# A change to a kernel

A Trainium2 kernel in raw Bass. Each change is traced through the code before it is run; then its result is given, and at the end why.

## The inputs

From the reference program:

~~~python
kernel_name = 'mk_conv_seq_d4_conv_nchw1024_r4_b827c9'
~~~

The reference program's inputs, by name, type and shape:

~~~text
x: float32 [1, 256, 32, 32]
L0_conv_mask: float32 [1, 4, 8, 8]
L0_conv_w1: float32 [64, 64, 1, 1]
L0_conv_w2: float32 [64, 16, 3, 3]
L0_conv_w3: float32 [256, 16, 1, 1]
L1_conv_w1: float32 [64, 256, 1, 1]
L1_conv_gn1_scale: float32 [64]
L1_conv_gn1_bias: float32 [64]
L1_conv_w_off: float32 [27, 64, 3, 3]
L1_conv_b_off: float32 [27]
L1_conv_w2: float32 [64, 64, 3, 3]
L1_conv_gn2_scale: float32 [64]
L1_conv_gn2_bias: float32 [64]
L1_conv_w3: float32 [256, 64, 1, 1]
L1_conv_gn3_scale: float32 [256]
L1_conv_gn3_bias: float32 [256]
L2_conv_w1: float32 [64, 256, 1, 1]
L2_conv_b1: float32 [64]
L2_conv_w_off: float32 [18, 64, 3, 3]
L2_conv_b_off: float32 [18]
L2_conv_w2: float32 [64, 64, 3, 3]
L2_conv_b2: float32 [64]
L2_conv_w3: float32 [256, 64, 1, 1]
L2_conv_b3: float32 [256]
L3_conv_theta_w: float32 [16, 256]
L3_conv_theta_b: float32 [16]
L3_conv_phi_w: float32 [16, 256]
L3_conv_phi_b: float32 [16]
L3_conv_g_w: float32 [16, 256]
L3_conv_g_b: float32 [16]
L3_conv_w_w: float32 [256, 16]
L3_conv_w_b: float32 [256]
L3_conv_bn_gamma: float32 [256]
L3_conv_bn_beta: float32 [256]
~~~

## The kernel

This version passes the check below. Parts that the changes do not touch are left out, as marked.

~~~python
from contextlib import ExitStack
import concourse.bass as bass
from concourse import mybir
F32 = mybir.dt.float32
F32R = mybir.dt.float32r
I32 = mybir.dt.int32
ALU = mybir.AluOpType
ACT = mybir.ActivationFunctionType
P = 128
C = 256
CT = C // P
H = W = 32
N = H * W
HALF = N // 2
TILES = N // P
ROWS = P // W
HID = 64
TAPS = 9
DENSE = 3
GTAPS = TAPS - DENSE
PAIRS = GTAPS // 2
CHUNKS = DENSE * TILES
PARTS = [(0, 4), (4, GTAPS)]
# ... lines 24 to 34 left out
CORNERS = 4
PATCH = CORNERS * HID
PW = W + 2
GROUPS0 = 4
G0 = HID // GROUPS0
D = 16
# ... lines 41 to 53 stand in the diff
B_C1 = 0
B_FT = [1, 0]
B_TPG = [1, 0]
B_OM = 2
B_ST = [2, 3]
B_SMALL = 3
B_OFF = 4
B_V = 0
B_V2 = 7
B_D = [4, 5]
B_Y = 6
# ... lines 65 to 67 left out
def conv_chain(nc, x_in, first_in, second_in, wb_in, out):
    with ExitStack() as ctx:
        def sb(name, shape, dt=F32):
            return ctx.enter_context(nc.sbuf_tensor(name, shape, dt))
        def sem(name):
            return ctx.enter_context(nc.semaphore(name))
# ... lines 74 to 80 left out
        fld = {}
# ... lines 82 to 86 left out
        ident = fld["ident"]
        mask_x = sb("mask_x", [HID, 8, W])
        mask = sb("mask", [P, N])
        w1bd = sb("w1bd", [P, CT, GROUPS0, G0])
        w2s = sb("w2s", [P, TAPS, 2, HID], F32R)
# ... lines 92 to 121 stand in the diff
        near_x = sb("near_x", [P, N])
        w2bd = (near_x[:, 0:TAPS * HID]
                .rearrange("p (t g o) -> p t g o", t=TAPS, g=GROUPS0))
        hat_x = sb("hat_x", [P, DENSE, N])
        mod_x = m0
        near_y = sb("near_y", [P, HRING, N])
        S_own = sb("S", [P, N])
        S = [S_own[:], x0[:, 0, :], x0[:, 1, :], mask[:]]
# ... lines 130 to 137 left out
        zeros = sb("zeros", [P, P])
# ... lines 139 to 145 left out
        ps = ctx.enter_context(nc.psum_tensor("ps", [P, 8, 512], F32))
# ... lines 147 to 154 left out
        s_low = sem("s_low")
        s_d = sem("s_d")
        s_c1 = [sem(f"s_c1_{b}") for b in range(3)]
# ... lines 158 to 164 stand in the diff
        s_c2 = [sem(f"s_c2_{b}") for b in range(3)]
        s_hid = [sem(f"s_hid{b}") for b in range(3)]
        s_c3 = [sem(f"s_c3_{b}") for b in range(3)]
# ... lines 168 to 173 left out
        s_pow = sem("s_pow")
        s_sb = sem("s_sb")
        s_tr = sem("s_tr")
# ... lines 177 to 183 stand in the diff
        s_gw = sem("s_gw")
        s_ga = sem("s_ga")
# ... lines 186 to 192 stand in the diff
        s_free = [sem(f"s_free{n}") for n in range(len(B_D))]
        s_y = sem("s_y")
        s_nx = sem("s_nx")
        s_hx = sem("s_hx")
        s_hxm = sem("s_hxm")
        s_ny = sem("s_ny")
# ... lines 199 to 210 left out
        def half(ap, h):
            return ap[:, h * HALF:(h + 1) * HALF]
# ... lines 213 to 216 left out
        def as_rows(ap):
            return ap.rearrange("p (y x) -> p y x", x=W)
        def quarter(m, h):
            return ps[:, B_C3 + 2 * m + h, :]
        def chunks_at(u):
            return range(sum(BESIDE[:u]), sum(BESIDE[:u + 1]))
# ... lines 223 to 228 stand in the diff
        order = [(b, i, axis, h) for b in range(2) for i in range(DENSE)
                 for axis in range(0, 3 - b, 2) for h in range(2)]
        def turn(*which):
            return order.index(which) % len(B_D), order.index(which) // len(B_D)
        def table_rows(tab, part):
            rows = tab.rearrange("r s e -> (r s) e").rearrange("(t p) e -> p t e", p=P)
# ... lines 235 to 254 left out
        def _(pool):
            pool.memset(zeros[:], 0.0).then_inc(s_zero, 1)
            pool.memset(split[:].bitcast(F32), 0.0).then_inc(s_const, 1)
            for b in range(2):
                pool.memset(offw[b][:].bitcast(F32), 0.0).then_inc(s_const, 1)
            pool.memset(feat[:, N:], 0.0).then_inc(s_const, 1)
# ... lines 261 to 266 left out
            def gathers(b):
                pool.wait_ge(s_tab[b], 32)
                for t in range(TILES):
                    done = b * TILES + t
                    if t % (TILES // 2) == 0:
                        pool.wait_ge(s_idx, 2 * b + t // (TILES // 2) + 1)
# ... lines 273 to 279 stand in the diff
                        ).then_inc(s_gather[b][t][int(k >= PARTS[1][0])], 16)
            power(1, P, 1)
# ... lines 282 to 287 left out
        def _(dve):
            steps = [0]
            bias_steps = [0]
            def then(ins):
                steps[0] += 1
                ins.then_inc(s_d, 1)
                dve.wait_ge(s_d, steps[0])
            def channel_stats(p, m, parts):
                for i in range(m):
                    then(dve.bn_aggr(mv[0:p, i, :], st[0:p, i, 0:parts, :].rearrange("p a b -> p (a b)")))
                for i in range(m):
                    ins = dve.scalar_tensor_tensor(out=mv[0:p, i, 1:2], in0=mv[0:p, i, 0:1],
                                                   scalar=mv[0:p, i, 0:1], in1=mv[0:p, i, 1:2],
                                                   op0=ALU.mult, op1=ALU.add)
                    ins.then_inc(s_mv, 1) if i == m - 1 else then(ins)
            def scale_bias(norm, p, m, mean, gamma, beta):
# ... lines 304 to 306 left out
                for i in range(m):
                    dve.scalar_tensor_tensor(out=nb[0:p, i:i + 1], in0=nb[0:p, i:i + 1],
                                             scalar=sc[0:p, i:i + 1], in1=beta[:, i:i + 1],
                                             op0=ALU.mult, op1=ALU.add).then_inc(s_sb, 1)
                bias_steps[0] += m
                dve.wait_ge(s_sb, bias_steps[0])
            def group_norm(norm, p, m, gamma, beta):
# ... lines 314 to 320 left out
                dve.tensor_scalar(var[0:p, 0:m], var[0:p, 0:m], -1.0, EPS, ALU.mult,
                                  ALU.add).then_inc(s_var, 1)
# ... lines 323 to 326 left out
            dve.tensor_tensor(w1bd[:], w1c[:, :, None, :].to_broadcast([P, CT, GROUPS0, G0]),
                              w1m[:, :, :, None].to_broadcast([P, CT, GROUPS0, G0]),
                              ALU.mult).then_inc(s_wbd, 1)
# ... lines 330 to 339 left out
            dve.tensor_tensor(w2s[:, :, 1], w2, w2s[:, :, 0].bitcast(F32),
                              ALU.subtract).then_inc(s_wbd, 1)
            dve.tensor_tensor(w3bd[:], fld["w3c"][:, None, :].to_broadcast([P, GROUPS0, HID]),
                              fld["w3m"][:, :, None].to_broadcast([P, GROUPS0, HID]),
                              ALU.mult).then_inc(s_wbd, 1)
            dve.wait_ge(s_const, 6)
            for h in range(2):
# ... lines 347 to 349 left out
                dve.scalar_tensor_tensor(out=half(m0[0:HID], h), in0=half(m0[0:HID], h), scalar=0.0,
                                         in1=half(mask[0:HID], h), op0=ALU.max,
                                         op1=ALU.mult).then_inc(s_masked, 1)
            dve.wait_ge(s_masked, 2)
            for h in range(2):
                dve.wait_ge(s_hi[0], h + 1)
                dve.tensor_tensor(split[HID:P, half_rows(h), 1:1 + W], as_rows(half(m0[0:HID], h)),
# ... lines 357 to 380 stand in the diff
                dve.wait_ge(s_low, h + 1)
                then(dve.tensor_tensor(half(m0[0:HID], h), ps[0:HID, B_OM + h, :],
                                       half(m0[0:HID], h), ALU.add))
                dve.scalar_tensor_tensor(out=hid[0][side(h)], in0=half(m0[0:HID], h), scalar=0.0,
                                         in1=half(mask[0:HID], h), op0=ALU.max,
                                         op1=ALU.mult).then_inc(s_hid[0], 1)
# ... lines 387 to 392 left out
            def split_image(b):
                for h in range(2):
                    rows = slice(1 + h * H // 2, 1 + (h + 1) * H // 2)
# ... lines 396 to 400 left out
                    dve.tensor_tensor(split[HID:P, rows, 1:1 + W], src, hi.bitcast(F32),
                                      ALU.subtract).then_inc(s_lo[b], 1)
            def weigh(b):
                dve.wait_ge(s_V, 3 * b + 3)
                dve.tensor_scalar(V2[:].rearrange("p t e -> p (t e)"), ps[:, B_V2, :], -1.0, None,
                                  ALU.mult).then_inc(s_weigh, 1)
                dve.tensor_reduce(VS[:, 2], ps[:, B_V2, :].rearrange("p (t e) -> p e t", e=HID),
                                  mybir.AxisListType.X, ALU.add).then_inc(s_weigh, 1)
                dve.tensor_scalar(V[:].rearrange("p t d e -> p (t d e)"),
                                  ps[:, B_V:B_V + 2, :].rearrange("p h n -> p (h n)"), -1.0, None,
                                  ALU.mult).then_inc(s_weigh, 1)
                dve.tensor_reduce(VS[:, 0:2].rearrange("p d e -> p (d e)"),
# ... lines 413 to 468 stand in the diff
                dve.wait_ge(s_hx, i + 1)
                for h in range(2):
                    n, count = turn(0, i, 2, h)
                    dve.wait_ge(s_free[n], count + 1)
                dve.tensor_tensor(hat_x[:, i], hat_x[:, i], mod_x[:], ALU.mult).then_inc(s_hxm, 1)
                dve.wait_ge(s_hxm, i + 1)
            def taps_and_corners(b):
                def product(c):
                    cd = b * CHUNKS + c
                    if c % TILES == 0:
                        if b == 0:
                            modulate(c // TILES)
                        else:
                            dve.wait_ge(s_hx, DENSE + c // TILES + 1)
                    dve.wait_ge(s_ny, cd + 1)
                    if cd >= SRING:
                        dve.wait_ge(s_dense, cd - SRING + 1)
                    dve.scalar_tensor_tensor(out=S[cd % SRING], in0=near_y[:, cd % HRING], scalar=1.0,
                                             in1=hat_x[:, c // TILES], op0=ALU.min,
                                             op1=ALU.mult).then_inc(s_S, 1)
                for u in range(UNITS):
                    chunks = list(chunks_at(u + 1))
# ... lines 491 to 497 stand in the diff
                    dve.tensor_tensor(
                        GW[:, :, k0:k1].rearrange("p c k e -> p k c e"),
                        G[:, (b * TILES + t) % RING, k0:k1].rearrange("p k (c e) -> p k c e", e=HID),
                        w.rearrange("p (k c) -> p k c", c=CORNERS)[:, :, :, None]
                        .to_broadcast([P, k1 - k0, CORNERS, HID]), ALU.mult).then_inc(s_gw, 1)
# ... lines 503 to 505 left out
                    dve.tensor_tensor(GA[:, :, k0:k1], GW[:, 0:2, k0:k1], GW[:, 2:4, k0:k1],
                                      ALU.add).then_inc(s_ga, 1)
# ... lines 508 to 512 left out
                    dve.tensor_tensor(GS[:, t % 2, k0:k1], GA[:, 0, k0:k1], GA[:, 1, k0:k1],
                                      ALU.add).then_inc(s_gs, 1)
# ... lines 515 to 530 left out
            for h, m in QUARTERS:
                dve.scalar_tensor_tensor(out=half(x2[:, m, :], h), in0=quarter(m, h),
                                         scalar=sc[:, m:m + 1], in1=half(x1[:, m, :], h),
                                         op0=ALU.mult, op1=ALU.add).then_inc(s_t[1], 1)
# ... lines 535 to 537 left out
            for q, (h, m) in enumerate(LAST_QUARTERS):
                if m:
                    dve.wait_ge(s_c3[2], q + 1)
                    dve.tensor_scalar(half(x3[:, m, :], h), quarter(m, h), fld["b2b3"][:, m:m + 1], 0.0,
                                      ALU.add, ALU.max).then_inc(s_xd[2], 1)
            for h in range(2):
                dve.wait_ge(s_pgm, h + 1)
                tiles = slice(h * TILES // 2, (h + 1) * TILES // 2)
# ... lines 546 to 552 left out
            dve.tensor_copy(at_w[0:D, :], ps[0:D, B_SMALL, 0:C]).then_inc(s_at, 1)
# ... lines 554 to 558 left out
            dve.tensor_scalar(var[:], mv[:, :, 1], EPS, None, ALU.add).then_inc(s_var, 1)
            scale_bias(4, P, CT, mv[:, :, 0], fld["bns"], fld["bnb"])
            for h in range(2):
                dve.scalar_tensor_tensor(out=half(yo[:, 1, :], h), in0=quarter(1, h),
                                         scalar=sc[:, 1:2], in1=half(x3[:, 1, :], h),
                                         op0=ALU.mult, op1=ALU.add).then_inc(s_finD, 1)
                dve.wait_ge(s_finA, h + 1)
                dve.tensor_tensor(half(yo[:, 0, :], h), half(yo[:, 0, :], h), half(x3[:, 0, :], h),
                                  ALU.add).then_inc(s_yo[0], 1)
        @block.scalar
        def _(act):
# ... lines 570 to 577 left out
            for h in range(2):
                act.wait_ge(s_c2[0], h + 1)
                act.activation(half(m0[0:HID], h), ps[HID:P, B_OM + h, :], ACT.Copy).then_inc(s_low, 1)
# ... lines 581 to 584 left out
            def features(b, scale, bias):
                act.wait_ge(s_c1[b], 1)
                for h in range(2):
                    act.activation(half(feat, h), ps[side(h), B_C1, :], ACT.Relu,
                                   scale=1.0 if scale is None else scale[side(h), 0:1],
                                   bias=bias[side(h), 0:1]).then_inc(s_pad[b], 1)
            def sampling(b):
# ... lines 592 to 594 left out
                for h in range(2):
                    act.wait_ge(s_omc, 2 * b + h + 1)
                    act.activation(half(om_sb, h), ps[0:2 * SLOT, B_OFF + h, :],
                                   ACT.Copy).then_inc(s_omA, 1)
                for h in range(2):
                    act.wait_ge(s_omA, 2 * b + h + 1)
# ... lines 601 to 611 stand in the diff
                done = b * DENSE + i
                if b:
                    act.wait_ge(s_S, (i + 1) * TILES)
                if done:
                    act.wait_ge(s_hx, done)
                for h in range(2):
# ... lines 618 to 624 stand in the diff
                act.activation(hat_x[:, i], near_x[:], ACT.Relu, scale=-1.0, bias=1.0).then_inc(s_hx, 1)
            def prepare_modulation(b, i):
                if i:
                    act.wait_ge(s_hxm, i)
# ... lines 629 to 636 stand in the diff
                        prepare_x(b, i)
                    if axis == 2:
                        prepare_modulation(b, i)
            def chunk(b, c):
                cd = b * CHUNKS + c
                if c % TILES == 0:
                    act.wait_ge(s_y, 2 * (b * DENSE + c // TILES + 1))
# ... lines 644 to 650 stand in the diff
                               bias=fld["b2b2"][side(h)]).then_inc(s_hid[2], 1)
            def result(h):
                act.wait_ge(s_c3[2], LAST_QUARTERS.index((h, 0)) + 1)
                act.activation(half(x3[:, 0, :], h), quarter(0, h), ACT.Relu,
                               bias=fld["b2b3"][:, 0:1]).then_inc(s_xa[2], 1)
            def phi_g(h):
# ... lines 657 to 663 stand in the diff
                        chunk(b, c)
                    if u == UNITS - 1 and b:
                        hidden(0)
                    t, part = divmod(u, len(PARTS))
                    act.wait_ge(s_st, b * UNITS + u + 1)
                    q = PART_PAIRS[part]
# ... lines 670 to 677 left out
            act.activation(hid[1][:], ps[:, B_C1, :], ACT.Relu,
                           scale=sc[:, 0:1], bias=nb[:, 0:1]).then_inc(s_hid[1], 2)
            for q, (h, m) in enumerate(QUARTERS):
                act.wait_ge(s_t[1], q + 1)
                act.activation(half(x2[:, m, :], h), half(x2[:, m, :], h), ACT.Relu,
                               bias=nb[:, m:m + 1]).then_inc(s_xd[1] if h else s_xa[1], 1)
# ... lines 684 to 691 left out
            for h in range(2):
                act.activation(half(th[0:D], h), ps[0:D, B_TPG[h], :], ACT.Identity,
                               bias=fld["thb"][0:D]).then_inc(s_th, 1)
            act.wait_ge(s_sb, 1 + 1 + CT + CT)
            for h in range(2):
                act.activation(half(yo[:, 0, :], h), quarter(0, h), ACT.Identity,
                               scale=sc[:, 0:1], bias=nb[:, 0:1]).then_inc(s_finA, 1)
                act.wait_ge(s_finD, h + 1)
                act.activation(half(yo[:, 1, :], h), half(yo[:, 1, :], h), ACT.Identity,
                               bias=nb[:, 1:2]).then_inc(s_yo[1], 1)
        @block.tensor
        def _(pe):
# ... lines 704 to 706 left out
            def conv1(b, weights, src, ready):
                for t in range(CT):
                    for h in range(2):
                        pe.wait_ge(ready[h], t + 1)
                        mm = pe.matmul(ps[side(h), B_C1, :], weights[:, t, :], half(src[:, t, :], h),
                                       start=(t == 0), stop=(t == CT - 1))
                mm.then_inc(s_c1[b], 1)
# ... lines 714 to 727 left out
            def features(b):
                for t in range(TILES):
                    for side in range(2):
# ... lines 731 to 736 left out
                        tr = pe.transpose(ps[:, B_FT[t // (TILES // 2)], at:at + HID],
                                          feat[:, first_col:first_col + P], ident[0:HID, 0:HID])
                    if t % (TILES // 2) == TILES // 2 - 1:
                        tr.then_inc(s_tr, 1)
                keep_clock(7, IDLE[10 + b])
                pe.wait_ge(s_offw, b + 1)
# ... lines 743 to 764 stand in the diff
                pe.matmul(quarter(m, h), fld["b2w3"][side(h), m * P:(m + 1) * P], hid[2][side(h)],
                          start=False, stop=True).then_inc(s_c3[2], 1)
            def deform(b, weights, dense_weights):
                w = weights.rearrange("p (q o) -> p q o", o=HID)
                for h in range(2):
                    pe.wait_ge(s_ftA if h else s_ftD, b + 1)
                    for t in range(4):
                        mm = pe.matmul(ps[:, B_V + h, t * P:(t + 1) * P],
                                       feat[:, (4 * h + t) * P:(4 * h + t + 1) * P],
                                       dense_weights[0:HID, 0:2 * HID], start=True, stop=True)
                    mm.then_inc(s_V, 1)
                if b:
                    pe.wait_ge(s_ny, CHUNKS)
                for t in range(TILES):
                    mm = pe.matmul(ps[:, B_V2, t * HID:(t + 1) * HID], feat[:, t * P:(t + 1) * P],
                                   dense_weights[0:HID, 2 * HID:], start=True, stop=True)
                mm.then_inc(s_V, 1)
                def positions(u):
                    for i, axis in prepared_at(u, b):
                        for h in range(2):
                            if axis == 1:
                                dst, full = ps[:, B_Y + h, :], s_y
                                if b + i:
                                    pe.wait_ge(s_ny, b * CHUNKS + i * TILES)
                                if i == 0:
                                    pe.wait_ge(s_weigh, 4 * b + 2)
                            else:
                                n, count = turn(b, i, axis, h)
                                dst, full = ps[:, B_D[n], :], s_full[n]
# ... lines 794 to 806 stand in the diff
                    i, t = divmod(c, TILES)
                    if t == 0:
# ... lines 809 to 813 left out
                    for h in range(2):
                        mm = pe.matmul(ps[side(h), B_C1, :], V2[:, t, :] if i == 2 else V[:, t, i, :],
                                       half(S[(b * CHUNKS + c) % SRING], h), start=False,
                                       stop=(c == CHUNKS - 1 and h == 0))
                        if c == CHUNKS - 1 and h == 0:
                            mm.then_inc(s_c2[b + 1], 1)
                    mm.then_inc(s_dense, 1)
                def pairs(u):
                    return PART_PAIRS[u % 2]
                def contract(u):
                    t = u // len(PARTS)
                    pe.wait_ge(s_sT, b * UNITS + u + 1)
                    for q in pairs(u):
                        mm = pe.matmul(ps[side(t // 4), B_C1, t % 4 * P:(t % 4 + 1) * P], w[:, q, :],
                                       sT[:, t % 2, q], start=False, stop=(u == UNITS - 1 and q == PAIRS - 1))
# ... lines 829 to 835 stand in the diff
                    i = u - (UNITS - len(RESIDUAL))
                    return QUARTERS[sum(RESIDUAL[:i]):sum(RESIDUAL[:i + 1])] if i >= 0 else []
                for u in range(UNITS):
# ... lines 839 to 842 left out
                    t, part = divmod(u, len(PARTS))
# ... lines 844 to 852 left out
                    for q in pairs(u):
                        mm = pe.transpose(ps[:, B_ST[part], q % 2 * P:(q % 2 + 1) * P],
                                          GS[:, t % 2, 2 * q:2 * q + 2, :].rearrange("p k e -> p (k e)"), ident)
                    mm.then_inc(s_st, 1)
# ... lines 857 to 864 left out
            def theta_phi_g(h):
                first = [m for half_of, m in LAST_QUARTERS if half_of == h]
                for i in first:
                    pe.wait_ge(s_xd[2] if i else s_xa[2], h + 1)
                    mm = pe.matmul(ps[0:4 * D, B_TPG[h], :], tpgw[:, i, :], half(x3[:, i, :], h),
                                   start=(i == first[0]), stop=(i == first[-1]))
                mm.then_inc(s_tpg, 1)
# ... lines 872 to 881 left out
            for t in range(CT):
                pe.wait_ge(s_x[t], 16)
                for h in range(2):
                    mm = pe.matmul(ps[0:HID, B_C1 + h, :], w1bd[:, t].rearrange("p g o -> p (g o)"),
# ... lines 886 to 890 left out
            for h in range(2):
                for k in range(TAPS):
# ... lines 893 to 895 left out
                    mm = pe.matmul(ps[:, B_OM + h, :], w2s[:, k].rearrange("p s o -> p (s o)"),
# ... lines 897 to 929 left out
            for t in range(TILES):
                mm = pe.matmul(ps[0:D, B_SMALL, 0:D], pg[:, t, D:2 * D], pg[:, t, 0:D],
                               start=(t == 0), stop=(t == TILES - 1))
            mm.then_inc(s_mtm, 1)
            keep_clock(7, IDLE[15])
            pe.wait_ge(s_mt, 1)
            pe.matmul(ps[0:D, B_SMALL, 0:C], mt[:], fld["www"][0:D], start=True, stop=True).then_inc(s_atm, 1)
# ... lines 937 to 943 left out
def constants():
    import numpy as np
    p = np.arange(P)
    w1m = np.zeros((P, CT, GROUPS0), np.float32)
    for t in range(CT):
# ... lines 949 to 972 stand in the diff
    at = 0
    for name, n in fields:
        a = parts[name]
        a = a.reshape(a.shape[0], -1)
# ... lines 977 to 979 left out
def lay_out(i):
    import numpy as np
    def col(v):
        return v.reshape(-1, P).T
    def twice(v):
# ... lines 985 to 990 stand in the diff
        return w.reshape(HID, HID, TAPS)[:, :, GTAPS:].transpose(1, 2, 0)
    def pairs(w):
        w = w.reshape(HID, HID, TAPS).transpose(2, 1, 0)[:GTAPS]
        return w.reshape(PAIRS, P, HID).transpose(1, 0, 2)
    def both(w):
        return np.concatenate([w.reshape(C, HID).T, w.reshape(C, HID).T])
    def rows(v):
        return np.broadcast_to(v.reshape(1, -1), (P, v.size))
    xy = [2 * k + 1 for k in range(TAPS)] + [2 * k for k in range(TAPS)]
    w1 = i["L0_conv_w1"].reshape(CT, 2, G0, HID).transpose(1, 3, 0, 2).reshape(P, CT * G0)
    m = i["L0_conv_mask"].reshape(GROUPS0, 64)
    w3 = i["L0_conv_w3"].reshape(GROUPS0, HID, G0).transpose(0, 2, 1).reshape(HID, HID)
    w2 = taps(i["L0_conv_w2"].reshape(GROUPS0, G0, G0, 3, 3).transpose(1, 0, 2, 3, 4)
              .reshape(G0, HID, 3, 3))
# ... lines 1005 to 1019 stand in the diff
                                         i["L3_conv_phi_w"], i["L3_conv_g_w"]])),
        "pgb": rows(np.concatenate([i["L3_conv_phi_b"], i["L3_conv_g_b"]])),
        "thb": i["L3_conv_theta_b"].reshape(D, 1),
        "www": i["L3_conv_w_w"].T, "bns": col(i["L3_conv_bn_gamma"]), "bnb": col(i["L3_conv_bn_beta"]),
    })
    return {"x": i["x"].reshape(CT, P, N), "first": pack(FIRST, parts), "second": pack(SECOND, parts),
# ... lines 1026 to 1039 left out
~~~

## The check

Each version is built for the chip and then run in the instruction-level simulator with its race detector on. The run must end, and the outputs must be finite and agree with the reference within bounds. A version can fail by a data race, a semaphore race, a deadlock, NaN or inf, wrong values, a read of memory that it has not written, or a refusal by the build. The simulator fills memory that was never written with NaN and refuses most reads of bytes that still belong to an earlier tile.

## Change 1, to the kernel above

~~~diff
--- before.py
+++ after.py
@@ -41,13 +41,15 @@
 EPS = 1e-5
 MAGIC = 1.5 * 2.0 ** 23
 SLOT = 32
+OM = 27
+PICK = 3 * GTAPS
 RING = 5
 FIRST = [("w1c", CT * G0), ("w1m", CT * GROUPS0), ("mask", 64), ("w2c", TAPS * G0),
          ("w2m", GROUPS0), ("w3c", HID), ("w3m", GROUPS0), ("ident", P)]
-SECOND = [("g2", P), ("g8", P), ("base", 3 * TILES * TAPS), ("dbase", 3 * CHUNKS), ("sel", 3 * DENSE), ("ramp", W + P),
-          ("b1w1", CT * HID), ("b1off", TAPS * 27), ("b1boff", 27), ("b1w2", PAIRS * HID), ("b1wd", DENSE * HID), ("b1w3", C),
+SECOND = [("g2", P), ("g8", P), ("own", 1 + TILES), ("sel", 3 * DENSE), ("ramp", 2 * W), ("pick", PICK),
+          ("b1w1", CT * HID), ("b1off", (TAPS + 1) * OM), ("b1w2", PAIRS * HID), ("b1wd", DENSE * HID), ("b1w3", C),
           ("gn1s", 1), ("gn1b", 1), ("gn2s", 1), ("gn2b", 1), ("gn3s", CT), ("gn3b", CT),
-          ("b2w1", CT * HID), ("b2off", TAPS * 18), ("b2boff", 18), ("b2w2", PAIRS * HID), ("b2wd", DENSE * HID), ("b2w3", C),
+          ("b2w1", CT * HID), ("b2off", (TAPS + 1) * OM), ("b2w2", PAIRS * HID), ("b2wd", DENSE * HID), ("b2w3", C),
           ("b2b1", 1), ("b2b2", 1), ("b2b3", CT),
           ("tpgw", CT * 4 * D), ("pgb", 2 * D), ("thb", 1), ("www", C),
           ("bns", CT), ("bnb", CT)]
@@ -92,30 +94,29 @@
         w3bd = sb("w3bd", [P, GROUPS0, HID])
         feat = sb("feat", [HID, N + W])
         split = sb("split", [P, PW, PW], F32R)
-        offw = [sb(f"offw{b}", [P, TAPS, 4, SLOT], F32R) for b in range(2)]
+        offw = [sb(f"offw{b}", [P, TAPS + 1, 2, SLOT], F32R) for b in range(2)]
+        aux_own = sb("aux", [P, N], F32R)
+        aux = aux_own[HID:HID + 4]
         om_sb = sb("om_sb", [2 * SLOT, N])
         om_split = sb("om_split", [P, N], F32R)
         m0 = sb("m0", [P, N])
         hid = 3 * [sb("hid", [P, HALF])]
         feat_t = sb("feat_t", [P, TILES, 2, HID])
-        bias_pos = [sb(f"bias_pos{b}", [P, 3, TILES, TAPS]) for b in range(2)]
-        pos = sb("pos", [P, 3, TILES * TAPS])
-        low = sb("low", [P, 2, TILES * TAPS])
-        row_y = sb("row_y", [P, TILES * TAPS])
-        dist = sb("dist", [P, 2, TILES * TAPS])
-        absd = sb("absd", [P, 2, 2, TILES * TAPS])
-        hat = sb("hat", [P, 2, 2, TILES * TAPS])
-        sig = sb("sig", [P, TILES * TAPS])
-        corner_w = sb("corner_w", [P, TILES * TAPS * CORNERS])
-        hat_m = sb("hat_m", [P, 2, TILES * TAPS])
-        idx = [sb(f"idx{b}", [P, TILES * TAPS], I32) for b in range(2)]
+        NP = TILES * GTAPS
+        low = sb("low", [P, TILES, 2 * GTAPS])
+        row_y = sb("row_y", [P, NP])
+        dist = sb("dist", [P, TILES, 2 * GTAPS])
+        absd = sb("absd", [P, 2, 2, NP])
+        hat = sb("hat", [P, 2, 2, NP])
+        sig = sb("sig", [P, NP])
+        corner_w = sb("corner_w", [P, NP * CORNERS])
+        hat_m = sb("hat_m", [P, 2, NP])
+        idx = [sb(f"idx{b}", [P, NP], I32) for b in range(2)]
         G = sb("G", [P, RING, GTAPS, PATCH])
         GW = sb("GW", [P, CORNERS, GTAPS, HID])
         GA = sb("GA", [P, 2, GTAPS, HID])
         GS = sb("GS", [P, 2, GTAPS, HID])
-        dbias = [sb(f"dbias{b}", [P, 3, DENSE, TILES]) for b in range(2)]
         sel = sb("sel", [P, DENSE, 3, P], F32R)
-        ramp = sb("ramp", [1, W + P], F32R)
         V = sb("V", [P, TILES, 2, HID])
         V2 = sb("V2", [P, TILES, HID])
         VS = sb("VS", [P, DENSE, HID])
@@ -158,7 +159,7 @@
         s_pad = [sem(f"s_pad{b}") for b in range(3)]
         s_hi = [sem(f"s_hi{b}") for b in range(3)]
         s_lo = [sem(f"s_lo{b}") for b in range(3)]
-        s_bpos = sem("s_bpos")
+        s_aux = sem("s_aux")
         s_offw = sem("s_offw")
         s_omA = sem("s_omA")
         s_omc = sem("s_omc")
@@ -177,7 +178,7 @@
         s_om = sem("s_om")
         s_ftA, s_ftD = sem("s_ftA"), sem("s_ftD")
         s_tab = [sem(f"s_tab{b}") for b in range(2)]
-        s_pos, s_idx, s_dist, s_abs = sem("s_pos"), sem("s_idx"), sem("s_dist"), sem("s_abs")
+        s_idx, s_dist, s_abs = sem("s_idx"), sem("s_dist"), sem("s_abs")
         s_hat, s_sig, s_w4 = sem("s_hat"), sem("s_sig"), sem("s_w4")
         s_gather = [[[sem(f"s_gather{b}_{t}_{part}") for part in range(len(PARTS))]
                      for t in range(TILES)] for b in range(2)]
@@ -186,7 +187,6 @@
         s_gs = sem("s_gs")
         s_sel = sem("s_sel")
         s_omhi, s_omlo = sem("s_omhi"), sem("s_omlo")
-        s_dbias = sem("s_dbias")
         s_V = sem("s_V")
         s_weigh = sem("s_weigh")
         s_full = [sem(f"s_full{n}") for n in range(len(B_D))]
@@ -223,6 +223,10 @@
         def prepared_at(u, b):
             return [(i, axis) for i in range(DENSE) for axis in range(3 - b)
                     if PREPARE[i][axis] == u]
+        def pixels_om(h):
+            return ps[:, B_OM + h, 0:TILES // 2 * PICK].rearrange("p (t o) -> p t o", o=PICK)
+        def places(h):
+            return pixels_om(h)[:, :, 0:2 * GTAPS]
         QUARTERS = [(h, m) for m in range(CT) for h in range(2)]
         OUT_QUARTERS = [(h, m) for h in range(2) for m in range(CT)]
         LAST_QUARTERS = [(0, 1), (0, 0), (1, 0), (1, 1)]
@@ -273,7 +277,7 @@
                     if done >= RING:
                         pool.wait_ge(s_gw, len(PARTS) * (done - RING + 1))
                     for k in range(GTAPS):
-                        n = t * TAPS + k
+                        n = t * GTAPS + k
                         pool.indirect_dma_start(
                             out=G[:, done % RING, k, :], out_offset=None, in_=table[b],
                             in_offset=bass.IndirectOffsetOnAxis(ap=idx[b][:, n:n + 1], axis=1),
@@ -357,24 +361,15 @@
                                   split[0:HID, half_rows(h), 1:1 + W].bitcast(F32),
                                   ALU.subtract).then_inc(s_lo[0], 1)
             dve.wait_ge(s_second, 16)
-            base = fld["base"].rearrange("p (a t k) -> p a t k", a=3, k=TAPS)
             dve.tensor_copy(sel[:].rearrange("p d a q -> p (d a) q"),
                             fld["sel"][:, :, None].to_broadcast([P, 3 * DENSE, P])).then_inc(s_sel, 1)
-            dve.tensor_copy(ramp[:], fld["ramp"][0:1, :]).then_inc(s_sel, 1)
-            dbase = fld["dbase"].rearrange("p (a d t) -> p a d t", a=3, d=DENSE)
+            dve.tensor_tensor(as_rows(aux), fld["ramp"][HID:HID + 4, None, 0:W].to_broadcast([4, H, W]),
+                              fld["ramp"][HID:HID + 4, W:2 * W, None].to_broadcast([4, H, W]),
+                              ALU.add).then_inc(s_aux, 1)
             def offset_operands(b):
-                bo = fld[f"b{b + 1}boff"].rearrange("p (a k) -> p a k", k=TAPS)
-                dve.tensor_tensor(dbias[b][:, 0:3 - b], dbase[:, 0:3 - b],
-                                  bo[:, 0:3 - b, GTAPS:, None].to_broadcast([P, 3 - b, DENSE, TILES]),
-                                  ALU.add).then_inc(s_dbias, 1)
-                n = (3 - b) * TAPS
-                for a in range(3 - b):
-                    dve.tensor_tensor(bias_pos[b][:, a], base[:, a],
-                                      bo[:, a, None, :].to_broadcast([P, TILES, TAPS]),
-                                      ALU.add).then_inc(s_bpos, 1)
-                w = fld[f"b{b + 1}off"].rearrange("p (t o) -> p t o", o=n)
-                then(dve.tensor_copy(offw[b][:, :, 0, 0:n], w))
-                dve.tensor_tensor(offw[b][:, :, 1, 0:n], w, offw[b][:, :, 0, 0:n].bitcast(F32),
+                w = fld[f"b{b + 1}off"].rearrange("p (t o) -> p t o", o=OM)
+                then(dve.tensor_copy(offw[b][:, :, 0, 0:OM], w))
+                dve.tensor_tensor(offw[b][:, :, 1, 0:OM], w, offw[b][:, :, 0, 0:OM].bitcast(F32),
                                   ALU.subtract).then_inc(s_offw, 1)
             offset_operands(0)
             for h in range(2):
@@ -413,56 +408,48 @@
                                   ps[:, B_V:B_V + 2, :].rearrange("p h (t e) -> p e (h t)", e=2 * HID),
                                   mybir.AxisListType.X, ALU.add).then_inc(s_weigh, 1)
             def sampling(b):
-                axes = 3 - b
                 dve.wait_ge(s_tr, 2 * b + 2)
                 dve.tensor_copy(feat_t[:, TILES // 2:].rearrange("p j s e -> p (j s e)"),
                                 ps[:, B_FT[1], :]).then_inc(s_ftD, 1)
                 if b:
                     dve.wait_ge(s_w4, 1)
-                if not b:
-                    dve.wait_ge(s_bpos, 5)
-                for h in range(2):
-                    om = (ps[:, B_OM + h, 0:TILES * SLOT]
-                          .rearrange("p (t s o) -> p t s o", s=2, o=SLOT))
+                for h in range(2):
+                    n = slice(h * NP // 2, (h + 1) * NP // 2)
                     tiles = slice(h * TILES // 2, (h + 1) * TILES // 2)
-                    n = slice(h * TILES // 2 * TAPS, (h + 1) * TILES // 2 * TAPS)
                     dve.wait_ge(s_om, 2 * b + h + 1)
-                    out_pos = pos[:, 0:axes, n].rearrange("p a (t k) -> p t a k", k=TAPS)
-                    for part, other in enumerate((bias_pos[b][:, 0:axes, tiles]
-                                                  .rearrange("p a t k -> p t a k"), out_pos)):
-                        dve.tensor_tensor(
-                            out_pos,
-                            om[:, :, part, 0:axes * TAPS].rearrange("p t (a k) -> p t a k", k=TAPS),
-                            other, ALU.add).then_inc(s_pos, 1)
-                        dve.wait_ge(s_pos, 4 * b + 2 * h + part + 1)
-                    then(dve.tensor_scalar(low[:, :, n], pos[:, 0:2, n], -0.5, 0.0, ALU.add, ALU.max))
-                    then(dve.tensor_scalar(low[:, :, n], low[:, :, n], MAGIC, MAGIC + W - 2,
+                    then(dve.tensor_scalar(low[:, tiles], places(h), -0.5, 0.0, ALU.add, ALU.max))
+                    then(dve.tensor_scalar(low[:, tiles], low[:, tiles], MAGIC, MAGIC + W - 2,
                                            ALU.add, ALU.min))
-                    then(dve.tensor_scalar(row_y[:, n], low[:, 1, n], MAGIC, float(W),
+                    then(dve.tensor_scalar(row_y[:, n].rearrange("p (t k) -> p t k", k=GTAPS),
+                                           low[:, tiles, GTAPS:], MAGIC, float(W),
                                            ALU.subtract, ALU.mult))
-                    dve.scalar_tensor_tensor(out=idx[b][:, n], in0=low[:, 0, n], scalar=MAGIC,
-                                             in1=row_y[:, n], op0=ALU.subtract,
-                                             op1=ALU.add).then_inc(s_idx, 1)
+                    dve.scalar_tensor_tensor(out=idx[b][:, n].rearrange("p (t k) -> p t k", k=GTAPS),
+                                             in0=low[:, tiles, 0:GTAPS], scalar=MAGIC,
+                                             in1=row_y[:, n].rearrange("p (t k) -> p t k", k=GTAPS),
+                                             op0=ALU.subtract, op1=ALU.add).then_inc(s_idx, 1)
                 for h in range(2):
                     dve.wait_ge(s_omhi, 2 * b + h + 1)
                     dve.tensor_tensor(half(om_split[2 * SLOT:], h), half(om_sb, h),
                                       half(om_split[0:2 * SLOT], h).bitcast(F32),
                                       ALU.subtract).then_inc(s_omlo, 1)
-                dve.scalar_tensor_tensor(out=dist[:], in0=low[:], scalar=MAGIC, in1=pos[:, 0:2],
-                                         op0=ALU.subtract, op1=ALU.subtract).then_inc(s_dist, 1)
+                for h in range(2):
+                    tiles = slice(h * TILES // 2, (h + 1) * TILES // 2)
+                    dve.scalar_tensor_tensor(out=dist[:, tiles], in0=low[:, tiles], scalar=MAGIC,
+                                             in1=places(h), op0=ALU.subtract,
+                                             op1=ALU.subtract).then_inc(s_dist, 1)
                 weigh(b)
                 dve.wait_ge(s_hat, b + 1)
                 hy = hat[:, :, 1, :]
                 if b == 0:
-                    dve.wait_ge(s_sig, 1)
+                    dve.wait_ge(s_sig, 2)
                     then(dve.tensor_tensor(hat_m[:], hat[:, :, 1, :],
-                                           sig[:, None, :].to_broadcast([P, 2, TILES * TAPS]), ALU.mult))
+                                           sig[:, None, :].to_broadcast([P, 2, NP]), ALU.mult))
                     hy = hat_m[:]
                 w4 = corner_w[:].rearrange("p (n x y) -> p n x y", x=2, y=2)
                 hx = hat[:, :, 0, :]
                 dve.tensor_tensor(
-                    w4, hx.rearrange("p r n -> p n r")[:, :, :, None].to_broadcast([P, TILES * TAPS, 2, 2]),
-                    hy.rearrange("p r n -> p n r")[:, :, None, :].to_broadcast([P, TILES * TAPS, 2, 2]),
+                    w4, hx.rearrange("p r n -> p n r")[:, :, :, None].to_broadcast([P, NP, 2, 2]),
+                    hy.rearrange("p r n -> p n r")[:, :, None, :].to_broadcast([P, NP, 2, 2]),
                     ALU.mult).then_inc(s_w4, 1)
                 dve.wait_ge(s_w4, b + 1)
             def modulate(i):
@@ -491,7 +478,7 @@
                     t, part = divmod(u, len(PARTS))
                     k0, k1 = PARTS[part]
                     done = b * UNITS + u
-                    w = corner_w[:, (t * TAPS + k0) * CORNERS:(t * TAPS + k1) * CORNERS]
+                    w = corner_w[:, (t * GTAPS + k0) * CORNERS:(t * GTAPS + k1) * CORNERS]
                     dve.wait_ge(s_gather[b][t][part], 16 * (k1 - k0))
                     if done >= 2:
                         dve.wait_ge(s_gs, done - 1)
@@ -601,11 +588,15 @@
                     act.activation(half(om_split[0:2 * SLOT], h), half(om_sb, h),
                                    ACT.Copy).then_inc(s_omhi, 1)
                 if b == 0:
-                    act.wait_ge(s_pos, 4)
-                    act.activation(sig[:], pos[:, 2], ACT.Sigmoid).then_inc(s_sig, 1)
-                act.wait_ge(s_dist, b + 1)
+                    act.wait_ge(s_om, 2)
+                    for h in range(2):
+                        act.activation(sig[:, h * NP // 2:(h + 1) * NP // 2].rearrange("p (t k) -> p t k", k=GTAPS),
+                                       pixels_om(h)[:, :, 2 * GTAPS:], ACT.Sigmoid).then_inc(s_sig, 1)
+                act.wait_ge(s_dist, 2 * b + 2)
                 for r in range(2):
-                    act.activation(absd[:, r], dist[:], ACT.Abs, bias=float(r)).then_inc(s_abs, 1)
+                    act.activation(absd[:, r].rearrange("p a (t k) -> p t a k", k=GTAPS),
+                                   dist[:].rearrange("p t (a k) -> p t a k", k=GTAPS),
+                                   ACT.Abs, bias=float(r)).then_inc(s_abs, 1)
                 act.wait_ge(s_abs, 2 * b + 2)
                 act.activation(hat[:], absd[:], ACT.Relu, scale=-1.0, bias=1.0).then_inc(s_hat, 1)
             def prepare_x(b, i):
@@ -618,7 +609,7 @@
                     n, count = turn(b, i, 0, h)
                     act.wait_ge(s_full[n], count + 1)
                     act.activation(half(near_x, h), ps[:, B_D[n], :], ACT.Abs,
-                                   bias=dbias[b][:, 0, i, 0:1]).then_inc(s_free[n], 1)
+                                   bias=fld["own"][:, 0:1]).then_inc(s_free[n], 1)
                 for h in range(2):
                     n, count = turn(b, i, 0, h)
                     act.wait_ge(s_free[n], count + 1)
@@ -629,8 +620,7 @@
                 for h in range(2):
                     n, count = turn(b, i, 2, h)
                     act.wait_ge(s_full[n], count + 1)
-                    act.activation(half(mod_x, h), ps[:, B_D[n], :], ACT.Sigmoid,
-                                   bias=dbias[b][:, 2, i, 0:1]).then_inc(s_free[n], 1)
+                    act.activation(half(mod_x, h), ps[:, B_D[n], :], ACT.Sigmoid).then_inc(s_free[n], 1)
             def prepare(b, u):
                 for i, axis in prepared_at(u, b):
                     if axis == 0:
@@ -644,7 +634,7 @@
                 if cd >= HRING:
                     act.wait_ge(s_S, cd - HRING + 1)
                 act.activation(near_y[:, cd % HRING], ps[:, B_Y:B_Y + 2, :].rearrange("p h n -> p (h n)"), ACT.Abs,
-                               bias=dbias[b][:, 1, c // TILES, c % TILES:c % TILES + 1]).then_inc(s_ny, 1)
+                               bias=fld["own"][:, 1 + c % TILES:2 + c % TILES]).then_inc(s_ny, 1)
             def hidden(h):
                 act.wait_ge(s_c2[2], h + 1)
                 act.activation(hid[2][side(h)], ps[side(h), B_C1, :], ACT.Relu,
@@ -657,7 +647,6 @@
                 act.wait_ge(s_tpg, h + 1)
                 act.activation(half(pgT, h), ps[2 * D:4 * D, B_TPG[h], :], ACT.Copy).then_inc(s_pgT, 1)
             def samples(b):
-                act.wait_ge(s_dbias, 2)
                 prepare(b, -1)
                 for u in range(UNITS):
                     for c in chunks_at(u + AHEAD):
@@ -743,22 +732,25 @@
                 def to_pixels(h):
                     pe.wait_ge(s_omA, 2 * b + h + 1)
                     for t in range(TILES // 2):
-                        om = pe.transpose(ps[:, B_OM + h, t * 2 * SLOT:(t + 1) * 2 * SLOT],
-                                          half(om_sb, h)[:, t * P:(t + 1) * P],
-                                          ident[0:2 * SLOT, 0:2 * SLOT])
+                        om = pe.matmul(ps[:, B_OM + h, t * PICK:(t + 1) * PICK],
+                                       half(om_sb, h)[:, t * P:(t + 1) * P], fld["pick"][0:2 * SLOT],
+                                       start=True, stop=True)
                     om.then_inc(s_om, 1)
                 for h in range(2):
                     for k in range(TAPS):
                         if h == 0 and k % 6 == 0:
                             pe.wait_ge(s_lo[b + 1], k // 6 + 1)
                         r = h * H // 2 + k // 3
-                        om = pe.matmul(ps[:, B_OFF + h, :],
+                        om = pe.matmul(ps[0:2 * SLOT, B_OFF + h, :],
                                        offw[b][:, k].rearrange("p s o -> p (s o)"),
                                        split[:, r:r + H // 2, k % 3:k % 3 + W],
-                                       start=(k == 0), stop=(k == TAPS - 1))
+                                       start=(k == 0), stop=False)
                         if h and k == 3:
                             to_pixels(0)
-                    om.then_inc(s_omc, 1)
+                    if not b:
+                        pe.wait_ge(s_aux, 1)
+                    pe.matmul(ps[0:2 * SLOT, B_OFF + h, :], offw[b][HID:HID + 4, TAPS].rearrange("p s o -> p (s o)"),
+                              half(aux, h), start=False, stop=True).then_inc(s_omc, 1)
                 to_pixels(1)
             def last_conv3(h, m):
                 pe.wait_ge(s_hid[2], h + 1)
@@ -794,13 +786,7 @@
                                 if count:
                                     pe.wait_ge(s_free[n], count)
                             mm = pe.matmul(dst, sel[:, i, axis, :], half(om_split, h),
-                                           start=True, stop=(axis == 2))
-                            if axis < 2:
-                                own = (ramp[:, None, 0:W] if axis == 0
-                                       else ramp[:, h * H // 2:(h + 1) * H // 2, None])
-                                mm = pe.matmul(dst, ramp[:, W:],
-                                               own.to_broadcast([1, H // 2, W]),
-                                               start=False, stop=True)
+                                           start=True, stop=True)
                             mm.then_inc(full, 1)
                 def dense(c):
                     pe.wait_ge(s_S, b * CHUNKS + c + 1)
@@ -829,7 +815,7 @@
                     if u == UNITS - 1:
                         mm.then_inc(s_c2[b + 1], 1)
                 if b == 0:
-                    pe.wait_ge(s_sel, 2)
+                    pe.wait_ge(s_sel, 1)
                 pe.wait_ge(s_omlo, 2 * b + 2)
                 positions(-1)
                 def residual_at(u):
@@ -949,24 +935,24 @@
         w1m[p, t, 2 * t + p // HID] = 1
     wm = np.zeros((P, GROUPS0), np.float32)
     wm[p, p % HID // G0] = 1
-    k = np.arange(TAPS)
-    base = np.zeros((P, 3, TILES, TAPS), np.float32)
-    t = np.arange(TILES)[None, :, None]
-    base[:, 0] = (p % W)[:, None, None] + k % 3 - 1 + 0 * t
-    base[:, 1] = (p // W)[:, None, None] + ROWS * t + k // 3 - 1
-    dbase = np.zeros((P, 3, DENSE, TILES), np.float32)
-    dbase[:, 0] = (GTAPS + np.arange(DENSE))[None, :, None] % 3 - 1 - (p % W)[:, None, None]
-    dbase[:, 1] = ((GTAPS + np.arange(DENSE))[None, :, None] // 3 - 1 - (p // W)[:, None, None]
-                   - ROWS * np.arange(TILES)[None, None, :])
+    own = np.zeros((P, 1 + TILES), np.float32)
+    own[:, 0] = -(p % W)
+    own[:, 1:] = -(p // W)[:, None] - ROWS * np.arange(TILES)
     sel = np.zeros((P, DENSE, 3), np.float32)
     for i in range(DENSE):
         for axis in range(3):
             sel[np.arange(4) * SLOT + axis * TAPS + GTAPS + i, i, axis] = 1
-    ramp = np.concatenate([np.arange(W), np.ones(P)])[None].astype(np.float32)
+    pick = np.zeros((P, PICK), np.float32)
+    for axis in range(3):
+        for k in range(GTAPS):
+            pick[np.arange(2) * SLOT + axis * TAPS + k, axis * GTAPS + k] = 1
+    ramp = np.zeros((P, 2, W), np.float32)
+    ramp[HID, 0] = ramp[HID + 3, 0] = 1
+    ramp[HID + 1, 0] = ramp[HID + 2, 1] = np.arange(W)
     return {"w1m": w1m, "w2m": wm, "w3m": wm, "ident": np.eye(P, dtype=np.float32),
             "g2": np.kron(np.ones((2, 2)), np.kron(np.eye(HID // 2), np.full((2, 2), 1 / 4))).astype(np.float32),
             "g8": np.kron(np.eye(P // 8), np.full((8, 8), 1 / 8)).astype(np.float32),
-            "base": base, "dbase": dbase, "sel": sel, "ramp": ramp}
+            "own": own, "sel": sel, "pick": pick, "ramp": ramp}
 def pack(fields, parts):
     import numpy as np
     packed = np.zeros((P, width(fields)), np.float32)
@@ -985,6 +971,17 @@
         return np.concatenate([v, v]).reshape(P, 1)
     def taps(w):
         return np.tile(w.reshape(w.shape[0], HID, TAPS).transpose(1, 2, 0), (2, 1, 1))
+    def offsets(w, bias):
+        laid = np.zeros((P, TAPS + 1, OM), np.float32)
+        n = bias.size
+        laid[:, :TAPS, :n] = taps(w)
+        k = np.arange(TAPS)
+        laid[HID + 0, TAPS, :n] = bias
+        laid[HID + 1, TAPS, 0:TAPS] = 1
+        laid[HID + 2, TAPS, TAPS:2 * TAPS] = 1
+        laid[HID + 3, TAPS, 0:TAPS] = k % 3 - 1
+        laid[HID + 3, TAPS, TAPS:2 * TAPS] = k // 3 - 1
+        return laid
     def channels(w):
         return w.reshape(w.shape[0], CT, P).transpose(2, 1, 0)
     def dense(w):
@@ -1005,15 +1002,15 @@
     parts = dict(constants())
     parts.update({
         "w1c": w1, "mask": np.tile(np.repeat(m, G0, 0), (2, 1)), "w2c": w2, "w3c": np.concatenate([w3, w3]),
-        "b1w1": channels(i["L1_conv_w1"].reshape(HID, C)), "b1off": taps(i["L1_conv_w_off"]),
-        "b1boff": rows(i["L1_conv_b_off"]), "b1w2": pairs(i["L1_conv_w2"]),
+        "b1w1": channels(i["L1_conv_w1"].reshape(HID, C)), "b1off": offsets(i["L1_conv_w_off"], i["L1_conv_b_off"]),
+        "b1w2": pairs(i["L1_conv_w2"]),
         "b1wd": dense(i["L1_conv_w2"]), "b2wd": dense(i["L2_conv_w2"]),
         "b1w3": both(i["L1_conv_w3"]),
         "gn1s": twice(i["L1_conv_gn1_scale"]), "gn1b": twice(i["L1_conv_gn1_bias"]),
         "gn2s": twice(i["L1_conv_gn2_scale"]), "gn2b": twice(i["L1_conv_gn2_bias"]),
         "gn3s": col(i["L1_conv_gn3_scale"]), "gn3b": col(i["L1_conv_gn3_bias"]),
-        "b2w1": channels(i["L2_conv_w1"].reshape(HID, C)), "b2off": taps(i["L2_conv_w_off"][xy]),
-        "b2boff": rows(i["L2_conv_b_off"][xy]), "b2w2": pairs(i["L2_conv_w2"]),
+        "b2w1": channels(i["L2_conv_w1"].reshape(HID, C)), "b2off": offsets(i["L2_conv_w_off"][xy], i["L2_conv_b_off"][xy]),
+        "b2w2": pairs(i["L2_conv_w2"]),
         "b2w3": both(i["L2_conv_w3"]),
         "b2b1": twice(i["L2_conv_b1"]), "b2b2": twice(i["L2_conv_b2"]), "b2b3": col(i["L2_conv_b3"]),
         "tpgw": channels(np.concatenate([i["L3_conv_theta_w"], i["L3_conv_theta_w"],
~~~

### Trace

1. The diff in order:
 - Fields: `base`, `dbase`, `boff` go; `own`, `pick` and wider `off` fields come; `ramp` becomes `2 * W`.
 - SBUF: `offw` becomes [P,10,2,32], `aux` is new, position tiles shrink to NP = 8*6 = 48, and `pos`, `bias_pos`, `dbias` and the `ramp` tile go.
 - Semaphores: `s_aux` replaces `s_bpos`; `s_pos` and `s_dbias` go.
 - `pixels_om` and `places` are views of banks 2 and 3.
 - Pool: index `t * GTAPS + k`.
 - DVE: writes `aux`; `offset_operands` shrinks; `low` and `dist` read PSUM; `s_sig` is awaited at 2.
 - DVE taps: `corner_w` is indexed by GTAPS.
 - ACT: sigmoid reads PSUM; `absd` is rearranged; biases come from `own`; the `s_dbias` wait goes.
 - PE: `to_pixels` multiplies by `pick`; the offset conv writes 64 partitions and gains a K=4 matmul; `positions` loses its ramp matmul; `s_sel` is awaited at 1.
 - Host: `own`, `pick`, `ramp`, `offsets`.

2. Host arithmetic. `taps(w)` is [128,9,n], laid in entries 0..8 and columns 0..n-1 of 27. Entry 9 has row 64 = bias, row 65 = 1 for x columns, row 66 = 1 for y columns, and row 67 = `k % 3 - 1` or `k // 3 - 1`. The packed width is 10*27 = 270, as in the field table. Ramp rows 64 and 67 give 1+0, row 65 gives x+0, and row 66 gives 0+y. So the channel at x=5, y=7, tap 8 holds conv+bias+5+1 for x and conv+bias+7+1 for y. The old `base` held the same 5+1 and 7+1.

3. Who writes `aux`? DVE, after `dve.wait_ge(s_second, 16)`, writes partitions 64..67 from `fld["ramp"][HID:HID + 4]`, also at 64, as [4,32,32]. All 1024 columns are filled, and the output is F32R, exact for 0..31. PE runs `if not b: pe.wait_ge(s_aux, 1)` before the first use. For b=1 that same queue has already passed the wait. `offw[b]` entry 9 comes from the two copies before `s_offw`, awaited at b+1. Columns 27..31 are covered by Pool's memset of the whole tile, and DVE waits `s_const` 6 earlier.

4. Is the offset conv group sound? Nine K=128 matmuls go into `ps[0:64, 4+h]`, the first with start, then a K=4 matmul at partitions 64..67 on both operands, with the same columns and stop. No start falls inside the group in that bank: `to_pixels(0)`, between k=3 and k=4 of h=1, starts in bank 2 while the group is in bank 5. `s_omc` rises on the final matmul only, values 1 and 2 for b=0, which is what ACT awaits. The read `ps[0:2 * SLOT]` covers exactly the written 64 rows.
 The narrowing from 128 columns to 64 raises a question about F32R. The Trainium skill's "PSUM" page says float32r matmuls force col_grp but clear only quadrants written; the output starts at 0, so quadrants 0 and 1 are cleared and accumulated.

5. `to_pixels`: lhsT is `om_sb` 64x128, rhs is `pick` 64x18, both fp32. Tile t lands at columns 18t to 18t+17; the last, t=3, ends at 72. Pick rows `32*s + 9*axis + k` sum hi-weight and lo-weight slots into column `6*axis+k`. For b=1, channels 18..26 are zero, so the axis-2 columns are finite. `pick` is loaded before `s_offw` through the DVE wait on `s_second`.

6. Position arithmetic. h=0 takes tiles 0..3 and n 0..23; h=1 takes 4..7 and 24..47. `places(h)` is [P,4,12], matching `low[:, tiles]`. `low[:, tiles, GTAPS:]` is y and `0:GTAPS` is x; `idx` is x+32y at t*6+k, the index Pool reads. The last is 7*6+5 = 47. `dist` subtracts MAGIC and then the position, with just one PSUM input. `absd[:, r]` viewed as p t a k matches `dist`. `s_dist` reaches 2 for b=0 and 4 for b=1, matching `2 * b + 2`. `s_abs` and `s_hat` keep their counts.

7. Does PSUM survive until the late `dist` and sigmoid reads? Banks 2 and 3 are next written by the `B_ST` transposes. Those need GS data, hence `s_gs`; the exact wait is in omitted lines. DVE produces GS after waiting `s_hat`, which follows `dist`, and for b=0 after `s_sig` 2. The producer chain puts both reads before those writes. For b=1, SBUF `dist` is rewritten only after `s_w4` and the b=0 `s_hat` wait.

8. Can ACT and DVE read one bank together? DVE needs `s_om` 2 before `places(1)` in bank 3, and later reads banks 2 and 3 for `dist`. ACT needs `s_om` 2 and reads `pixels_om(0)`, then `pixels_om(1)`. No semaphore orders sigmoid against the `low` or `dist` reads, in the same quadrants. The removed `s_pos` path had ACT read SBUF instead. The skill's "PSUM" page states that on the chip even read against read collides, which is a real hardware hazard. No bytes are written by either, so there is no value race; the check is the simulator, and the printed lines do not settle whether its detector counts two reads. This stays the open point.

9. Dense side. `sel` picks rows `32*s+9*axis+6+i` from hi and lo halves, so near_x = |position_x - p%32| with `own[:,0]`, and near_y uses `-(p//32) - 4t`; both equal the removed dbias plus ramp terms. The modulation bias is now inside `om`. `start=True, stop=True` is a complete group. `s_sel` has one increment left and is awaited at 1. ACT's reads of `own` follow `s_full`, whose PE matmuls follow `s_sel`, which follows the load. Removing the `s_dbias` wait leaves nothing unordered.

10. Reuse of `B_D` banks 4 and 5 after the offset conv: `positions(-1)` still waits `s_omlo` 2b+2, which follows `s_omhi` and `s_omA`, the last readers of `B_OFF`. Precision: positions near 32 go through fp32 `om_sb` and the hi/lo split, leaving a residual far under one pixel. SBUF shrinks on balance: `aux` adds 4 KiB per partition, while each `offw` falls from 4608 to 2560 bytes and many tiles go.

11. Shapes, counts and producer chains close. The riskiest new access is `pixels_om(h)[:, :, 2 * GTAPS:]` read by ACT beside DVE's `places(h)`. Its data is closed by `act.wait_ge(s_om, 2)` and its reuse by `dve.wait_ge(s_sig, 2)`; only a detector that counts read against read in a bank would object. The forecast is a pass, with B as the main alternative.

Verdict before the run: it passes the check (chance of passing: 69 in 100).

### Result

The version failed with a data race.

~~~text
PsumBankConflict: PSUM bank conflict (core 0): Activation READ(ps) and the earlier DVE READ(ps) both use PSUM bank 2, partitions 0-31, and nothing orders them: the earlier instruction is DVE instruction #40 and engine Activation is only synchronized with DVE instructions through #38.
Prior Instruction I-474 : DVE TensorScalarPtr wait:S[s_om]>=1 out=[dt.float32@low_set:[[96, 128], [1, 48]]] in=[dt.float32@ps_set+1024:[[4096, 128], [18, 4], [1, 12]], -0.5, 0] op0=AluOpType.add reverse0=False op1=AluOpType.max reverse1=False apply_transpose=False is_tensor_scalar_addr=False is_scalar_tensor_tensor=False is_tensor_tensor_scan=False negate_second_output=False  update:S[s_d]++1
Current Instruction I-1089 : ACT Activation wait:S[s_om]>=2 out=[dt.float32@sig_set:[[48, 128], [1, 24]]] in=[dt.float32@ps_set+1036:[[4096, 128], [18, 4], [1, 6]], 0, 1, 0] func=ActivationFunctionType.Sigmoid  update:S[s_sig]++1
~~~

## Trying a fix

Step 8 found it: I-474 is DVE's `low` read of `places(0)`, I-1089 the sigmoid of `pixels_om(0)`, both in bank 2. `s_om` orders only PE before each. Waiting for `s_dist` 2 puts both sigmoids after DVE's `low` and `dist` reads in banks 2 and 3.

~~~diff
--- before.py
+++ after.py
@@ -589,5 +589,5 @@
                                    ACT.Copy).then_inc(s_omhi, 1)
                 if b == 0:
-                    act.wait_ge(s_om, 2)
+                    act.wait_ge(s_dist, 2)
                     for h in range(2):
                         act.activation(sig[:, h * NP // 2:(h + 1) * NP // 2].rearrange("p (t k) -> p t k", k=GTAPS),
~~~

Both `dist` reads carry an `s_dist` increment, follow all `low` reads and need `s_om` 2, so one wait covers the data and both banks. No cycle appears: ACT issues `s_omhi`, which DVE awaits ahead of `dist`, before the sigmoids, and DVE awaits `s_sig` only after `dist`. Later bank writes stay behind `s_sig`. The remaining risk is a second fault past this point, in the new dense biases or the values. Chance of passing: 86 in 100.

The patched version passed the check.

The run confirms that waiting for `s_dist` 2 lets the check pass; the patched version was not run on a chip. It cures the fault by ordering the readers. The forecast's "Later bank writes stay behind `s_sig`" partly rests on left-out lines. The patch gives up overlap of the sigmoids with DVE's `low` and `dist` work. Waiting for `s_idx` 2, with DVE awaiting `s_sig` 2 before `dist`, would also separate them.

## Why change 1 failed

The deciding rule is in the Trainium skill's "PSUM" page: two engines that access one bank and quadrant at the same time collide, reads included, even at disjoint columns. On a chip, overlapping reads raise `PSUM_COLLISION` and mostly return wrong data. This kernel's own overlap was not run on a chip.

Before the change, the sigmoid waited for `s_pos` 4 and read `pos[:, 2]` in SBUF. DVE alone of the two read the position data from PSUM.

The trace in hindsight. Step 8 found the exact pair, then left it as "the open point" on the ground that "the printed lines do not settle whether its detector counts two reads". The check's text names data races without mentioning bank conflicts, but the page it cited includes reads against reads, and the result shows that the race detector reports them.

Its "so there is no value race" gives false comfort: neither engine writes, but that page measures wrong data from colliding reads.

Step 11 then closed the access with `act.wait_ge(s_om, 2)` and `dve.wait_ge(s_sig, 2)`. The first orders PE before ACT. The second holds back only DVE work after `dist`. Neither separates the sigmoid from the `low` or `dist` reads.

The recounted numbers in steps 2, 5, 6 and 10 hold: 270 columns, an end at 72, a last index of 47, and 4608 to 2560 bytes.

To carry over. When a change moves an operand from an SBUF copy to a direct PSUM read, list every other engine's accesses to that bank and quadrant, reads included, and find the wait, or the chain of waits, that orders each pair. A shared wait on the producer does not order two readers.
